# A change to a kernel

A Trainium2 kernel in raw Bass. Each change is traced through the code before it is run; then its result is given, and at the end why.

## The inputs

From the reference program:

~~~python
kernel_name = 'mk_xattn_ffn_d4_seqx_r8_2c2b5d'
~~~

The reference program's inputs, by name, type and shape:

~~~text
x: float32 [2, 512, 128]
ctx_1024: float32 [2, 77, 128]
mask_Bx16xSxS2_bk1: bool [2, 16, 512, 77]
L0_xattn_gamma_media: float32 [128]
L0_xattn_beta_media: float32 [128]
L0_xattn_gamma_lat: float32 [128]
L0_xattn_beta_lat: float32 [128]
L0_xattn_Wq: float32 [128, 1024]
L0_xattn_bq: float32 [1024]
L0_xattn_Wkv: float32 [128, 2048]
L0_xattn_bkv: float32 [2048]
L0_xattn_Wo: float32 [1024, 128]
L0_xattn_bo: float32 [128]
L0_ffn_Wr: float32 [128, 8]
L0_ffn_br: float32 [8]
L0_ffn_W1: float32 [8, 128, 256]
L0_ffn_b1: float32 [8, 256]
L0_ffn_W2: float32 [8, 256, 128]
L0_ffn_b2: float32 [8, 128]
L1_xattn_Wq: float32 [128, 128]
L1_xattn_Wk: float32 [128, 128]
L1_xattn_Wv: float32 [128, 128]
L1_xattn_Wp: float32 [128, 128]
L1_xattn_bp: float32 [128]
L1_ffn_weight: float32 [128, 128]
L1_ffn_aux_weight1: float32 [128, 128]
L1_ffn_aux_weight2: float32 [128, 128]
L1_ffn_bias: float32 [128]
L2_xattn_Wq: float32 [128, 128]
L2_xattn_bq: float32 [128]
L2_xattn_Wk: float32 [128, 128]
L2_xattn_bk: float32 [128]
L2_xattn_Wv: float32 [128, 128]
L2_xattn_bv: float32 [128]
L2_xattn_Wo: float32 [128, 128]
L2_xattn_bo: float32 [128]
L2_ffn_clip_x: float32 [1]
L2_ffn_clip_down: float32 [1]
L2_ffn_w_gate: float32 [352, 128]
L2_ffn_w_up: float32 [352, 128]
L2_ffn_w_down: float32 [128, 352]
L3_xattn_Wq: float32 [128, 128]
L3_xattn_bq: float32 [128]
L3_xattn_Wk: float32 [128, 128]
L3_xattn_bk: float32 [128]
L3_xattn_Wv: float32 [128, 128]
L3_xattn_bv: float32 [128]
L3_xattn_Wo: float32 [128, 128]
L3_xattn_bo: float32 [128]
L3_ffn_w_gate: float32 [384, 128]
L3_ffn_w_up: float32 [384, 128]
L3_ffn_w_down: float32 [128, 384]
~~~

## The kernel

This version passes the check below. Parts that the changes do not touch are left out, as marked.

~~~python
from contextlib import ExitStack
import concourse.bass as bass
from concourse import mybir
ALU = mybir.AluOpType
ACT = mybir.ActivationFunctionType
AX = mybir.AxisListType
F32 = mybir.dt.float32
BF16 = mybir.dt.bfloat16
U8 = mybir.dt.uint8
F32R = mybir.dt.float32r
P = 128
B = 2
NT = 8
TPB = NT // B
# ... lines 15 to 19 left out
        self.engine, self.semaphore, self.made = engine, semaphore, 0
    def add(self, instruction):
        instruction.then_inc(self.semaphore, 1)
        self.made += 1
    def settle(self):
        self.engine.wait_ge(self.semaphore, self.made)
def build(nc, a, out):
    S = a["x"].shape[1]
    D = a["x"].shape[2]
    NC = a["ctx_1024"].shape[1]
    H0 = a["L0_xattn_Wq"].shape[1] // D
    NK = S + NC
    NCH = TPB + 1
    U0 = H0 * B
    SC0 = float(D) ** -0.5
    E, _, F1 = a["L0_ffn_W1"].shape
    FT = F1 // P
    SC1 = 16 ** -0.5
    HM = a["mask_Bx16xSxS2_bk1"].shape[1]
# ... lines 39 to 46 left out
    I2 = a["L2_ffn_w_gate"].shape[0]
    I3 = a["L3_ffn_w_gate"].shape[0]
# ... lines 49 to 51 left out
    assert D == P and S == TPB * P
    with ExitStack() as ctx:
        def sb(name, shape, dt=F32):
            return ctx.enter_context(nc.sbuf_tensor(name, shape, dt))
        def sem(name):
            return ctx.enter_context(nc.semaphore(name))
        bank = ctx.enter_context(nc.psum_tensor("bank", [P, 8, 512], F32))
        x = sb("x_residual", [P, NT, D])
        ident = sb("ident", [P, P])
        ones = sb("ones", [P, P])
        minus_half = sb("minus_half", [P, 16])
        xn = sb("xn", [P, NT, D])
        xnT = sb("xnT", [P, B, S])
# ... lines 65 to 70 left out
        ctxT = sb("ctxT", [P, B, NC])
        ctx_stats = sb("ctx_stats", [NC, B, 6])
        ctx_meanvar = sb("ctx_meanvar", [NC, B, 2])
# ... lines 74 to 84 stand in the diff
        kv_lat = [sb(f"kv_lat_{n}", [P, NT, D], F32R) for n in ("hi", "lo")]
        kv_ctx = [sb(f"kv_ctx_{n}", [NC, B, D], F32R) for n in ("hi", "lo")]
        VROWS = ["L0_xattn_bq", "bv0", "L0_ffn_b1", "L2_xattn_bq", "L2_xattn_bk", "L3_xattn_bq", "L3_xattn_bk",
                 "L2_xattn_bv", "L3_xattn_bv"]
        vsrc = {n: a[n] for n in VROWS if n != "bv0"}
        vsrc["bv0"] = a["L0_xattn_bkv"][H0 * D:]
        vsrc["L0_ffn_b1"] = a["L0_ffn_b1"].rearrange("e f -> (e f)")
        vrow, nrow = {}, 0
        for n in VROWS:
            k = vsrc[n].shape[0] // D
            vrow[n] = (nrow, k)
            nrow += k
        FIRST = 2 * H0
# ... lines 98 to 100 left out
        bq0_scaled = sb("bq0_scaled", [P, H0])
        bv0_wide = sb("bv0_wide", [P, 2, P])
        shared = sb("shared", [P, 4 * H0 * D + B * TPB * NK])
        wq0 = shared[:, 0:H0 * D]
        wkv0 = shared[:, H0 * D:3 * H0 * D]
        wo0 = shared[:, 3 * H0 * D:4 * H0 * D].rearrange("p (h d) -> p h d", h=H0)
        wT0 = sb("wT0", [P, 2, 3, P])
        ab0 = sb("ab0", [P, H0, 2 * P + 1])
        a_now = [sb(f"a_now_{n}", [P, P], F32R) for n in ("hi", "lo")]
        qT = [sb(f"qT_{n}", [P, B, S], F32R) for n in ("hi", "lo")]
        at = 4 * H0 * D
        prob = [shared[:, at + b * TPB * NK:at + (b + 1) * TPB * NK].rearrange("p (i k) -> p i k", i=TPB)
                for b in range(B)]
        SLOT = (0, 1, 2, 0, 1)
        probT = [sb(f"probT_{n}", [P, 3, S], F32R) for n in ("hi", "lo")]
        queries = sb("queries", [P, B, S])
# ... lines 117 to 122 left out
        w1_now = [part[:].rearrange("p c s -> p (c s)")[:, 0:2 * F1].rearrange("p (n f) -> p n f", n=2)
                  for part in probT]
# ... lines 125 to 141 left out
        hT = sb("hT", [P, 2, FT, B, S])
# ... lines 143 to 157 left out
        turned = hT[:].rearrange("p a j b s -> p (a j b s)")[:, 0:B * S].rearrange("p (b s) -> p b s", b=B)
# ... lines 159 to 161 left out
        assert NT * HM * NC // 4 <= 3 * H0 * D
# ... lines 163 to 192 left out
        val, at = late(0, IT, B, S)
        val2, at = late(at, IT, B, S)
        tanh_out = shared[:, at:at + 2 * S].rearrange("p (n s) -> p n s", n=2)
        silu = shared[:, at + 2 * S:at + 4 * S].rearrange("p (n s) -> p n s", n=2)
        t3 = hT[:].rearrange("p a j b s -> p (a j b s)")[:, 0:IT * B * S].rearrange("p (i b s) -> p i b s", i=IT, b=B)
        w1_half = w1[:].rearrange("p e f -> p (e f)").bitcast(BF16)
        xqT = w1_half[:, 0:B * S].rearrange("p (b s) -> p b s", b=B)
        hq = w1_half[:, B * S:(1 + IT) * B * S].rearrange("p (i b s) -> p i b s", i=IT, b=B)
# ... lines 201 to 215 left out
        wn3 = sb("wn3", [P, 3 * IT * 4, 32])
        wmax3 = sb("wmax3", [P, 3 * IT * 4])
# ... lines 218 to 224 stand in the diff
        h_scale = sb("h_scale", [P, 1])
        h_inv = sb("h_inv", [P, 1])
# ... lines 227 to 235 left out
        in_x = [sem("in_x0"), sem("in_x1")]
        in_ctx = sem("in_ctx")
# ... lines 238 to 244 stand in the diff
        pool_step = sem("pool_step")
        ctx_var_ok = sem("ctx_var_ok")
# ... lines 247 to 250 left out
        xn_ok = sem("xn_ok")
# ... lines 252 to 254 left out
        cT_ok = sem("cT_ok")
        vcol_in_psum = sem("vcol_in_psum")
        vcol_ok = sem("vcol_ok")
        bv_wide_ok = sem("bv_wide_ok")
        bv_used = sem("bv_used")
# ... lines 260 to 264 left out
        bias0_ok = sem("bias0_ok")
# ... lines 266 to 268 left out
        cT_lo_ok = sem("cT_lo_ok")
# ... lines 270 to 277 left out
        kvT_hi_ok = [sem("kvT_hi_ok0"), sem("kvT_hi_ok1")]
        kvT_lo_ok = [sem("kvT_lo_ok0"), sem("kvT_lo_ok1")]
# ... lines 280 to 346 left out
        w2T_ok = sem("w2T_ok")
        w3T_in_psum = sem("w3T_in_psum")
# ... lines 349 to 357 stand in the diff
        gu_up_ok = sem("gu_up_ok")
        gu_silu_ok = sem("gu_silu_ok")
# ... lines 360 to 377 left out
        HALF = (NK // 2 + 3) // 4 * 4
        def chunk_keys(c):
            return P if c < TPB else NC
        def scores0(i):
            pair = bank[:, 2 * (i % 2):2 * (i % 2) + 2, :].rearrange("p b n -> p (b n)")
            return pair[:, S - HALF:S - HALF + NK]
        PT_BANK = ((4, 5, 4, 5, 4), (5, 4, 5, 4, 5))
        def wait_from(eng, semaphore, count):
            if not isinstance(count, int) or count > 0:
                eng.wait_ge(semaphore, count)
        def slot_free(eng, u, c):
            wait_from(eng, pv_done, NCH * u + c + 1 - (2, 2, NCH, 3, 3)[c])
        def run_heads(eng, step):
# ... lines 391 to 396 left out
            with eng.Fori(2, H0 - 1) as h:
                head(h)
            head(H0 - 1, True)
        def from_unit(n, u):
            return not isinstance(u, int) or u >= n
        def keep_warm(at, count):
            for _ in range(count):
                nc.tensor.matmul(bank[:, at, :].rearrange("p (n m) -> p n m", n=4), ones[:],
                                 ones[:].unsqueeze(1).to_broadcast([P, 4, P]), start=True, stop=True)
        def split_matmul(out, lhsT, rhs, first=True, last=True):
            nc.tensor.matmul(out, lhsT[HI], rhs[HI], start=first, stop=False)
            nc.tensor.matmul(out, lhsT[HI], rhs[LO], start=False, stop=False)
# ... lines 409 to 428 stand in the diff
                    .then_inc(in_vec, 16)
            sp.dma_start(w1[:], a["L0_ffn_W1"].rearrange("e h f -> h e f")).then_inc(in_moe, 16)
            sp.dma_start(w2[:], a["L0_ffn_W2"].rearrange("e (j p) o -> p e j o", p=P)).then_inc(in_moe, 16)
            sp.dma_start(wr[:], a["L0_ffn_Wr"]).then_inc(in_moe, 16)
            sp.dma_start(br[:], a["L0_ffn_br"].partition_broadcast(P)).then_inc(in_moe, 16)
            sp.dma_start(b2[:], a["L0_ffn_b2"]).then_inc(in_moe, 16)
            for n, name in ((L1Q, "xattn_Wq"), (L1K, "xattn_Wk"), (L1V, "xattn_Wv"), (L1P, "xattn_Wp"),
                            (L1F, "ffn_weight"), (L1A, "ffn_aux_weight1"), (L1B, "ffn_aux_weight2")):
                sp.dma_start(l1w[:, n, :], a["L1_" + name]).then_inc(in_l1, 16)
            sp.dma_start(bp1[:], a["L1_xattn_bp"].partition_broadcast(P)).then_inc(in_l1, 16)
            sp.dma_start(fbias1[:], a["L1_ffn_bias"].partition_broadcast(P)).then_inc(in_l1, 16)
            for n in range(2):
                for m, name in enumerate(("Wq", "Wk", "Wv", "Wo")):
                    sp.dma_start(w16[:, n, m, :], a[f"L{n + 2}_xattn_{name}"]).then_inc(in_l16[n], 16)
                sp.dma_start(bo16[:, n, :], a[f"L{n + 2}_xattn_bo"].partition_broadcast(P)).then_inc(in_l16[n], 16)
            for m, name in enumerate(("gate", "up")):
                w = a["L2_ffn_w_" + name]
                sp.dma_start(wn2[:, m, 0:2 * P].rearrange("p (i d) -> p i d", i=2),
                             w[0:2 * P, :].rearrange("(i p) d -> p i d", p=P)).then_inc(in_f2, 16)
                sp.dma_start(wn2[0:rows2[2], m, 2 * P:3 * P], w[2 * P:I2, :]).then_inc(in_f2, 16)
                sp.dma_start(wn3[:, 4 * IT * m:4 * IT * (m + 1), :].rearrange("p (i b) k -> p i (b k)", i=IT),
                             a["L3_ffn_w_" + name].rearrange("(i p) d -> p i d", p=P)).then_inc(in_f3, 16)
            sp.dma_start(wn2[:, 2, 0:I2], a["L2_ffn_w_down"]).then_inc(in_f2, 16)
            sp.dma_start(wn3[:, 8 * IT:12 * IT, :].rearrange("p b k -> p (b k)"), a["L3_ffn_w_down"])\
                .then_inc(in_f3, 16)
            sp.dma_start(clip[:, 0:1], a["L2_ffn_clip_x"].partition_broadcast(P)).then_inc(in_f2, 16)
            sp.dma_start(clip[:, 1:2], a["L2_ffn_clip_down"].partition_broadcast(P)).then_inc(in_f2, 16)
            sp.wait_ge(wT_in_psum, H0)
            for t in range(NT):
                b, i = t // TPB, t % TPB
                sp.dma_start(maskb[:, t, :].rearrange("p (h k) -> p h k", h=HM),
                             a["mask_Bx16xSxS2_bk1"][b, :, i * P:(i + 1) * P, :].rearrange("h p k -> p h k"))\
                    .then_inc(in_mask, 16)
            sp.wait_ge(x_final, 1)
            sp.dma_start(out.rearrange("b (t p) d -> p b t d", p=P),
                         x[:].rearrange("p (b t) d -> p b t d", b=B)).then_inc(out_done, 16)
            sp.wait_ge(out_done, 16)
        @block.gpsimd
        def _(pool):
            own = Steps(pool, pool_step)
            nc.gpsimd.memset(ones[:], 1.0).then_inc(const_made, 1)
            nc.gpsimd.memset(minus_half[:], -0.5).then_inc(const_made, 1)
            own.add(nc.gpsimd.memset(ident[:], 0.0))
            own.settle()
            nc.gpsimd.affine_select(out=ident[:], in_=ident[:], compare_op=ALU.not_equal, fill=1.0, base=0,
# ... lines 474 to 478 left out
            for b in range(B):
                c = slice(TPB * b, TPB * (b + 1))
# ... lines 481 to 492 left out
            if NK % 2:
                for part in kvT:
                    nc.gpsimd.memset(part[:, :, NK:NK + 1].bitcast(F32), 0.0).then_inc(pad_ok, 1)
# ... lines 496 to 504 left out
            pool.wait_ge(bias0_ok, 1)
            pool.wait_ge(xn_ok, NT)
# ... lines 507 to 520 left out
            pool.wait_ge(cT_ok, 2)
# ... lines 522 to 533 left out
            def add_bias(k, bias):
                pool.wait_ge(xn_ok, NT * (k + 1))
                nc.gpsimd.tensor_tensor(x[:], x[:], bias.unsqueeze(1).to_broadcast([P, NT, D]), ALU.add)\
                    .then_inc(x_biased, 1)
            def whole_weights2():
# ... lines 539 to 553 left out
                nc.gpsimd.tensor_scalar(diag_down[:], ident[:], wscale2[:, 6:7], None, ALU.mult).then_inc(wq2_ok, 1)
            def whole_weights3(m):
# ... lines 556 to 563 left out
                nc.gpsimd.tensor_tensor(w, w, wscale3[:, c].unsqueeze(2).to_broadcast([P, 4 * IT, 32]), ALU.mult)\
                    .then_inc(wq3_ok, 1)
            for h in range(1, H0):
# ... lines 567 to 571 left out
            def spread_kv(n):
                pool.wait_ge(kv16_ok, 3 * (n + 1))
                if n:
                    pool.wait_ge(s16_in_psum, NT)
                for b in range(B):
                    nc.gpsimd.tensor_tensor(k_blocks[:, b], k16T[:, n, b, :].unsqueeze(1).to_broadcast([P, HM, NC]),
                                            head_of_row[:].unsqueeze(2).to_broadcast([P, HM, NC]), ALU.mult)\
                        .then_inc(kv16_spread, 1)
                    half = half_of_row[:].unsqueeze(1)
                    by_pair = v_pair[:, n, b, :].rearrange("p (c h d) -> p c h d", c=NPAIR, h=2)
                    for hd in range(2):
                        nc.gpsimd.tensor_scalar(va_pair[:, n, b, :, hd, 0:DH], by_pair[:, :, hd, :],
                                                half_of_row[:, hd:hd + 1], None, ALU.mult).then_inc(kv16_spread, 1)
                    nc.gpsimd.tensor_copy(va_pair[:, n, b, :, :, DH], half.to_broadcast([P, NPAIR, 2]))\
                        .then_inc(kv16_spread, 1)
                    by_head = v_left[:, n, b, :].rearrange("p (h d) -> p h d", h=HM)
                    for g in range(2):
                        nc.gpsimd.tensor_tensor(va_left[:, n, b, LH * g:LH * (g + 1), 0:DH],
                                                by_head[:, LH * g:LH * (g + 1), :],
                                                left_of_row[:].unsqueeze(2).to_broadcast([LP, LH, DH]), ALU.mult)\
                            .then_inc(kv16_spread, 1)
                        nc.gpsimd.tensor_copy(va_left[:, n, b, LH * g:LH * (g + 1), DH], left_of_row[:])\
                            .then_inc(kv16_spread, 1)
            def less_maximum(t, n):
                pool.wait_ge(max16_ok, NT * n + t + 1)
                nc.gpsimd.tensor_tensor(s16[:, t % 2], s16[:, t % 2],
                                        neg_max16[:, t % 2, :].unsqueeze(2).to_broadcast([P, HM, NC]), ALU.add)\
# ... lines 599 to 602 left out
            def expert_weights(e, side):
                one = slice(e, e + 1)
                wait_from(pool, h_in_psum, FT * B * (e - 1))
                nc.gpsimd.tensor_copy(w1_now[HI][:, side:side + 1, :], w1[:, one, :]).then_inc(w1_upper_ok, 1)
                pool.wait_ge(w1_upper_ok, e + 1)
                nc.gpsimd.tensor_tensor(w1_now[LO][:, side:side + 1, :], w1[:, one, :],
                                        w1_now[HI][:, side:side + 1, :].bitcast(F32), ALU.subtract)\
# ... lines 610 to 617 left out
            spread_kv(0)
# ... lines 619 to 621 left out
            for t in range(NT):
# ... lines 623 to 630 left out
                own.add(nc.gpsimd.tensor_scalar(spoil, keep16[:], -1.0, 3e38, ALU.add, ALU.mult))
                own.settle()
# ... lines 633 to 640 stand in the diff
                pool.wait_ge(gu_up_ok, n + 1)
                nc.gpsimd.tensor_tensor(val[0:r, i, b, :], val[0:r, i, b, :], silu[0:r, n % 2, :], ALU.mult)\
# ... lines 643 to 647 left out
            inverse_root(7)
        @block.tensor
# ... lines 650 to 656 stand in the diff
                    nc.tensor.transpose(bank[:, 6, b * P:b * P + NC], ctx_norm[:, b, :], ident[0:NC, 0:NC])
                for b in range(B):
                    last = nc.tensor.transpose(bank[:, 6, (B + b) * P:(B + b) * P + NC], ctx_tok[:, b, :],
                                               ident[0:NC, 0:NC])
                last.then_inc(cT_in_psum, 1)
                for t in range(NT):
                    pe.wait_ge(xn_ok, t + 1)
                    nc.tensor.transpose(bank[:, 4 + t // TPB, (t % TPB) * P:(t % TPB + 1) * P], xn[:, t, :], ident[:])\
                        .then_inc(xT_in_psum, 1)
            for h in range(H0 + 1):
# ... lines 667 to 675 stand in the diff
                        last = nc.tensor.transpose(bank[:, h % 2, n * P:(n + 1) * P], w, ident[:])
                    last.then_inc(wT_in_psum, 1)
                if h == 1:
# ... lines 679 to 684 stand in the diff
                    rb = 2 + g % 2
                    pe.wait_ge(wT_ok, g + 1)
# ... lines 687 to 689 left out
                    nc.tensor.matmul(bank[:, rb, P:2 * P], wT0[:, g % 2, 2, :], wo0[:, g, :], start=True, stop=True)
                    nc.tensor.matmul(bank[:, rb, 2 * P:2 * P + 1], wT0[:, g % 2, 1, :], bq0_scaled[:, g:g + 1],
# ... lines 692 to 702 stand in the diff
                    .then_inc(q_in_psum, 1)
            def scores(u, b, i):
# ... lines 705 to 708 left out
                q = [part[:, b, i * P:(i + 1) * P] for part in qT]
                wide = NK + NK % 2
                left, right = bank[:, first, S - HALF:S], bank[:, first + 1, 0:wide - HALF]
                for stationary, moving in ((HI, HI), (HI, LO), (LO, HI)):
                    begin, end = stationary == moving, stationary == LO
                    nc.tensor.matmul(left, q[stationary], kvT[moving][:, b, 0:HALF], start=begin, stop=end)
                    last = nc.tensor.matmul(right, q[stationary], kvT[moving][:, b, HALF:wide], start=begin, stop=end)
                last.then_inc(scores_ok, 1)
            def transpose_chunk(u, b, c):
# ... lines 718 to 721 left out
                for i in range(TPB):
                    last = nc.tensor.transpose(bank[0:n, PT_BANK[b][c], i * P:(i + 1) * P],
                                               prob[b][:, i, c * P:c * P + n], ident[:])
                last.then_inc(pT_in_psum, 1)
            def attend(u, b, c):
# ... lines 727 to 730 left out
                kv = [kv_lat[m][:, TPB * b + c, :] if c < TPB else kv_ctx[m][:, b, :] for m in (HI, LO)]
                split_matmul(bank[:, 6, :], kv, [part[0:n, SLOT[c], :] for part in probT], c == 0, c == NCH - 1)\
# ... lines 733 to 758 left out
            pe.wait_ge(wT_ok, H0)
            nc.tensor.transpose(bank[:, 1, 0:nrow - FIRST], vec_rows[:], ident[0:nrow - FIRST, 0:nrow - FIRST])\
# ... lines 761 to 768 stand in the diff
            pe.wait_ge(pad_ok, 2)
            pe.wait_ge(vcol_ok, 5)
            keep_warm(5, 2)
            run_heads(pe, step)
            def l1_products(n):
                if n == 0:
                    pe.wait_ge(in_l1, 16 * 9)
                    pe.wait_ge(prob_ok, TPB * U0)
                    nc.tensor.transpose(bank[:, 0, 0:P], l1w[:, L1Q, :], ident[:])
                    nc.tensor.transpose(bank[:, 0, P:2 * P], l1w[:, L1F, :], ident[:])
# ... lines 779 to 799 left out
            output(H0 - 1, 0, U0)
            attend(U0 - 1, B - 1, NCH - 1)
            output(H0 - 1, B - 1, U0)
            def norm_transposes(k, quantised=None):
                for t in range(NT):
                    if quantised is None:
                        pe.wait_ge(xn_ok, NT * k + t + 1)
                    else:
                        pe.wait_ge(xq_ok, B * quantised + t // TPB + 1)
                    nc.tensor.transpose(bank[:, 4 + t // TPB, (t % TPB) * P:(t % TPB + 1) * P], xn[:, t, :], ident[:])\
# ... lines 810 to 815 left out
            keep_warm(6, 3)
            norm_transposes(1)
            keep_warm(6, 1)
            normed(1)
            def hidden(e, side):
                pe.wait_ge(w1_now_ok, e + 1)
                for j in range(FT):
                    for b in range(B):
                        n = j * B + b
                        if isinstance(e, int) and e == 0:
# ... lines 826 to 829 left out
                        split_matmul(bank[:, n, :], [part[:, side, j * P:(j + 1) * P] for part in w1_now],
                                     [part[:, b, :] for part in qT]).then_inc(h_in_psum, 1)
            def expert_out(e, side):
                for b in range(B):
                    pe.wait_ge(h_ok, FT * B * e + FT * B)
                    if isinstance(e, int) and e == 0:
# ... lines 836 to 853 left out
            for t in range(NT):
                last = nc.tensor.transpose(bank[0:E, 4 + t // TPB, (t % TPB) * P:(t % TPB + 1) * P],
                                           gate[:, t, :], ident[:])
# ... lines 857 to 889 left out
                                            start=True, stop=True)
                last.then_inc(kv16_in_psum, 1)
# ... lines 892 to 902 stand in the diff
                    pe.wait_ge(xnT_b_ok[b], k)
                    nc.tensor.matmul(bank[:, 6 + b, :], w16[:, n, WQ, :], xnT[:, b, :], start=True, stop=True)\
# ... lines 905 to 916 left out
                def transposes(t):
# ... lines 918 to 923 left out
                    for c in range(NPAIR):
                        last = nc.tensor.transpose(bank[:, 4 + c // 4, (c % 4) * P:(c % 4 + 1) * P],
                                                   p16[:, z, 2 * PK * c:2 * PK * (c + 1)], ident[:])
                    last.then_inc(p16T_in_psum, 1)
                    for g in range(2):
                        first = HM * PK + LP * g
                        last = nc.tensor.transpose(bank[0:LP, 6, g * P:(g + 1) * P], p16[:, z, first:first + LP],
                                                   ident[:])
# ... lines 932 to 948 left out
                keep_warm(4, 1)
# ... lines 950 to 953 left out
                for t in range(NT + 1):
                    if t + 2 < NT:
                        scores(t + 2)
                    elif t > NT - 2:
                        pe.wait_ge(s16_taken, NT * (n + 1))
                        keep_warm(0, 2)
# ... lines 960 to 964 left out
                keep_warm(3, 1)
                for t in range(NT):
                    pe.wait_ge(o16_ok, NT * n + t + 1)
                    last = nc.tensor.transpose(bank[:, t // TPB, (t % TPB) * P:(t % TPB + 1) * P], o16[:, t, :],
                                               ident[:])
# ... lines 970 to 1015 left out
            nc.tensor.matmul(bank[:, 3, 0:P], ones[:], diag_down[:], start=True, stop=True).then_inc(w2T_in_psum, 1)
            keep_warm(5, 3)
# ... lines 1018 to 1021 left out
            for m in range(3):
                for i in range(IT):
                    last = nc.tensor.transpose(bank[:, m, i * P:(i + 1) * P], w3[:, m, i, :], ident[:])
            last.then_inc(w3T_in_psum, 1)
            keep_warm(5, 6)
            global_max(0, 1)
            norm_transposes(5, 0)
            keep_warm(6, 1)
# ... lines 1030 to 1051 left out
            keep_warm(3, 3)
            attention16(1, 6)
            keep_warm(5, 5)
            global_max(2, 1)
            norm_transposes(7, 1)
            keep_warm(6, 1)
# ... lines 1058 to 1069 left out
            keep_warm(0, 8)
            global_max(5, 1)
            keep_warm(0, 3)
# ... lines 1073 to 1080 left out
        def _(act):
            xs = a["x"].rearrange("b (t p) d -> b p t d", p=P)
            act.dma_start(ctx_tok[:], a["ctx_1024"].rearrange("b k d -> k b d")).then_inc(in_ctx, 16)
            for b in range(B):
                act.dma_start(x[:, TPB * b:TPB * (b + 1), :], xs[b]).then_inc(in_x[b], 16)
# ... lines 1086 to 1091 stand in the diff
                    if h >= 2:
                        act.wait_ge(ab_in_psum, h - 1)
                    nc.scalar.activation(wT0[:, h % 2, :, :],
                                         bank[:, h % 2, 0:3 * P].rearrange("p (n m) -> p n m", n=3), ACT.Copy)\
                        .then_inc(wT_ok, 1)
                if h == 0:
                    act.wait_ge(vcol_in_psum, 1)
                    nc.scalar.activation(vec_cols[:, 0:FIRST], bank[:, 6, 0:FIRST], ACT.Copy).then_inc(vcol_ok, 1)
                    nc.scalar.activation(bq0_scaled[:], bank[:, 6, 0:H0], ACT.Copy, scale=SC0).then_inc(vcol_ok, 1)
                    act.wait_ge(vcol_ok, 2)
                    act.wait_ge(const_made, 1)
                if h < H0:
                    if h >= 2:
                        act.wait_ge(bv_used, h - 1)
                    col = vrow["bv0"][0] + h
                    nc.scalar.activation(bv0_wide[:, h % 2, :], ones[:], ACT.Identity, scale=vec_cols[:, col:col + 1])\
# ... lines 1108 to 1112 left out
                if h == H0:
                    act.wait_ge(cT_in_psum, 1)
                    cT = bank[:, 6, :].rearrange("p (n b k) -> p n b k", n=2, b=B)
                    nc.scalar.activation(kvT[HI][:, :, S:NK], cT[:, 0, :, 0:NC], ACT.Copy).then_inc(cT_ok, 1)
                    nc.scalar.activation(ctxT[:], cT[:, 1, :, 0:NC], ACT.Copy).then_inc(cT_ok, 1)
                    for b in range(B):
                        act.wait_ge(xT_in_psum, TPB * (b + 1))
                        nc.scalar.activation(kvT[HI][:, b, 0:S], bank[:, 4 + b, :], ACT.Copy).then_inc(kvT_hi_ok[b], 1)
            def query(h, b):
# ... lines 1122 to 1129 left out
                nc.scalar.activation(qT[HI][:, b, :], q_full, ACT.Copy).then_inc(q_hi_ok, 1)
# ... lines 1131 to 1137 left out
            def evacuate(u, b, c):
# ... lines 1139 to 1141 left out
                nc.scalar.activation(probT[HI][0:n, SLOT[c], :], bank[0:n, PT_BANK[b][c], :], ACT.Copy)\
# ... lines 1143 to 1178 left out
            act.wait_ge(ab_ok, H0)
# ... lines 1180 to 1192 left out
            for b in range(B):
                act.wait_ge(xnT_b_ok[b], 1)
                nc.scalar.activation(qT[HI][:, b, :], xnT[:, b, :], ACT.Copy).then_inc(xn_hi_ok, 1)
# ... lines 1196 to 1257 left out
            for b in range(B):
                act.wait_ge(s1_ok, b + 1)
                part = s1[:, TPB * b:TPB * (b + 1), :]
                nc.scalar.activation(part, part, ACT.Exp, scale=SC1).then_inc(p1_ok, 1)
# ... lines 1262 to 1268 left out
            for b in range(B):
                act.wait_ge(tanh_in_ok, b + 1)
                part = tanh_in[:, TPB * b:TPB * (b + 1), :]
                nc.scalar.activation(part, part, ACT.Tanh).then_inc(tanh_ok, 1)
# ... lines 1273 to 1306 left out
            for b in range(B):
                for i in range(IT):
                    n = IT * b + i
                    for m, to in enumerate((val2, val)):
# ... lines 1311 to 1336 left out
        def _(dve):
# ... lines 1338 to 1346 left out
            def layer_stats(b):
# ... lines 1348 to 1354 left out
                c = slice(TPB * b, TPB * (b + 1))
# ... lines 1356 to 1359 left out
            dve.wait_ge(ctx_rstd_ok, 1)
            for b in range(B):
# ... lines 1362 to 1372 stand in the diff
                for t in range(TPB * b, TPB * (b + 1)):
                    own.add(nc.vector.tensor_scalar(xn[:, t, :], x[:, t, :], meanvar[:, t, 0:1], rstd[:, t:t + 1],
# ... lines 1375 to 1393 stand in the diff
                nc.vector.tensor_copy(kv_lat[HI][:, c, :], xn[:, c, :]).then_inc(kv_lat_ok, 1)
                dve.wait_ge(kv_lat_ok, 2 * b + 1)
                nc.vector.tensor_tensor(kv_lat[LO][:, c, :], xn[:, c, :], kv_lat[HI][:, c, :].bitcast(F32),
                                        ALU.subtract)\
                    .then_inc(kv_lat_ok, 1)
            dve.wait_ge(ctx_norm_ok, 1)
            nc.vector.tensor_copy(kv_ctx[HI][:], ctx_norm[:]).then_inc(kv_lat_ok, 1)
# ... lines 1401 to 1408 stand in the diff
                nc.vector.tensor_reduce(neg_max[:, b, i:i + 1], scores0(i), AX.X, ALU.max, negate=True)\
                    .then_inc(max_ok, 1)
            def evacuate(u, b, c):
                n = chunk_keys(c)
                dve.wait_ge(pT_hi_ok, NCH * u + c + 1)
                nc.vector.tensor_tensor(probT[LO][0:n, SLOT[c], :], bank[0:n, PT_BANK[b][c], :],
                                        probT[HI][0:n, SLOT[c], :].bitcast(F32), ALU.subtract).then_inc(pT_lo_ok, 1)
            def query(u, b):
                dve.wait_ge(q_hi_ok, u + 1)
                nc.vector.tensor_tensor(qT[LO][:, b, :], q_full, qT[HI][:, b, :].bitcast(F32), ALU.subtract)\
# ... lines 1419 to 1435 left out
            def row_max(to, src, axis=AX.X):
# ... lines 1437 to 1449 left out
            def weight_scales3():
                dve.wait_ge(in_f3, 16 * 3)
                own.add(nc.vector.tensor_reduce(wmax3[:], wn3[:], AX.X, ALU.max, apply_absolute_value=True))
# ... lines 1453 to 1456 left out
            def step(h, b, c, last):
# ... lines 1458 to 1468 left out
                if c == TPB and isinstance(u, int) and u == 1:
                    weight_scales2()
                if c == TPB and isinstance(u, int) and u == B + 1:
# ... lines 1472 to 1479 left out
            def layer_norm(k, result):
                def normalise(b):
                    dve.wait_ge(rstd_ok, B * k + b + 1)
                    for t in range(TPB * b, TPB * (b + 1)):
                        nc.vector.tensor_scalar(xn[:, t, :], x[:, t, :], meanvar[:, t, 0:1], rstd[:, t:t + 1],
                                                ALU.subtract, ALU.mult).then_inc(xn_ok, 1)
# ... lines 1486 to 1535 left out
            nc.vector.tensor_tensor(top_diff[:], top[1][:], top[0][:], ALU.subtract).then_inc(diff_ok, 1)
# ... lines 1537 to 1574 left out
            for b in range(B):
                dve.wait_ge(s1_in_psum, b + 1)
                src = bank[:, b, 0:TPB * NC].rearrange("p (i k) -> p i k", i=TPB)
                own.add(nc.vector.tensor_reduce(neg_max1[:, TPB * b:TPB * (b + 1)], src, AX.X, ALU.max, negate=True))
                own.settle()
                nc.vector.tensor_tensor(batch(s1, b), src,
                                        neg_max1[:, TPB * b:TPB * (b + 1)].unsqueeze(2).to_broadcast([P, TPB, NC]),
                                        ALU.add).then_inc(s1_ok, 1)
            for b in range(B):
                dve.wait_ge(p1_ok, b + 1)
                own.add(nc.vector.tensor_reduce(sum1[:, TPB * b:TPB * (b + 1)], batch(s1, b), AX.X, ALU.add))
# ... lines 1586 to 1588 left out
            for b in range(B):
                dve.wait_ge(o1_in_psum, b + 1)
                nc.vector.tensor_tensor(turned[:, b, :].rearrange("p (c i) -> p i c", i=TPB),
                                        bank[:, 4 + b, :].rearrange("p (i c) -> p i c", i=TPB),
                                        inv1[:, TPB * b:TPB * (b + 1)].unsqueeze(2).to_broadcast([P, TPB, D]),
# ... lines 1594 to 1598 left out
            for b in range(B):
                dve.wait_ge(res_in_psum, B + b + 1)
                nc.vector.tensor_tensor(batch(tanh_in, b), bank[:, 6 + b, :].rearrange("p (i d) -> p i d", i=TPB),
                                        fbias1[:].unsqueeze(1).to_broadcast([P, TPB, D]), ALU.add)\
# ... lines 1603 to 1607 left out
            def attention16(n, k, result):
# ... lines 1609 to 1613 left out
                for t in range(NT + LAG):
# ... lines 1615 to 1626 left out
                    if t >= LAG:
# ... lines 1628 to 1639 left out
                        nc.vector.tensor_tensor(o16[:, t - LAG, :].rearrange("p (h d) -> p h d", h=HM), o[:, :, 0:DH],
                                                inv16[:, y, :].unsqueeze(2).to_broadcast([P, HM, DH]), ALU.mult)\
                            .then_inc(o16_ok, 1)
                    if t < NT:
                        dve.wait_ge(s16_taken, m + 1)
                        if m >= 2 and n == 0:
                            dve.wait_ge(spoil16_ok, m - 1)
                        nc.vector.tensor_reduce(neg_max16[:, z, :], s16[:, z], AX.X, ALU.max, negate=True)\
# ... lines 1648 to 1658 stand in the diff
            attention16(0, 4, result3)
            dve.wait_ge(clip_tanh_ok, 1)
            scalars(clip_sig[:], clip_sig[:], 0.5, 0.5, ALU.mult, ALU.add)
            layer_norm(5, lambda b: add_result(2, b))
            dve.wait_ge(xn_ok, NT * 6)
            row_max(pmax[:, 0:1], xn[:], AX.XY).then_inc(pmax_ok, 1)
# ... lines 1665 to 1668 left out
            for b in range(B):
                scalars(batch(xn, b), batch(xn, b), x_inv[:], RNE, ALU.mult, ALU.add)
                nc.vector.tensor_scalar(batch(xn, b), batch(xn, b), RNE + 127, RNE - 128, ALU.min, ALU.max)\
# ... lines 1672 to 1696 left out
            row_max(pmax[:, 0:1], unit_max[:, 0, :]).then_inc(pmax_ok, 1)
# ... lines 1698 to 1709 left out
            def result5(b):
                dve.wait_ge(res_in_psum, B * 3 + b + 1)
                own.add(nc.vector.tensor_tensor(batch(tanh_in, b),
                                                bank[:, 6 + b, :].rearrange("p (i d) -> p i d", i=TPB),
                                                down_scale[:].unsqueeze(1).to_broadcast([P, TPB, D]), ALU.mult))
# ... lines 1715 to 1725 left out
            dve.wait_ge(xn_ok, NT * 8)
            row_max(pmax[:, 0:1], xn[:], AX.XY).then_inc(pmax_ok, 1)
# ... lines 1728 to 1743 left out
            row_max(pmax[:], unit_max[:]).then_inc(pmax_ok, 1)
# ... lines 1745 to 1765 left out
            row_max(pmax[:, 0:1], unit_max[:, 0, 0:B]).then_inc(pmax_ok, 1)
# ... lines 1767 to 1782 left out
            row_max(pmax[:, 0:1], unit_max[:, 0, 0:B]).then_inc(pmax_ok, 1)
# ... lines 1784 to 1813 left out
~~~

## The check

Each version is built for the chip and then run in the instruction-level simulator with its race detector on. The run must end, and the outputs must be finite and agree with the reference within bounds. A version can fail by a data race, a semaphore race, a deadlock, NaN or inf, wrong values, a read of memory that it has not written, or a refusal by the build. The simulator fills memory that was never written with NaN and refuses most reads of bytes that still belong to an earlier tile.

## Change 1, to the kernel above

~~~diff
--- before.py
+++ after.py
@@ -74,11 +74,7 @@
         ctx_var_eps = sb("ctx_var_eps", [NC, B])
         ctx_rstd = sb("ctx_rstd", [NC, B])
         ctx_norm = sb("ctx_norm", [NC, B, D])
-        gamma_ctx = sb("gamma_ctx", [NC, D])
-        beta_ctx = sb("beta_ctx", [NC, D])
-        gamma_lat = sb("gamma_lat", [P, D])
-        beta_lat = sb("beta_lat", [P, D])
-        bo0 = sb("bo0", [P, D])
+        norm_rows = sb("norm_rows", [1, 5, D])
         out_bias0 = sb("out_bias0", [P, D])
         HI, LO = range(2)
         kvT = [sb(f"kvT_{n}", [P, B, NK + NK % 2], F32R) for n in ("hi", "lo")]
@@ -218,7 +214,7 @@
         wscale3 = sb("wscale3", [P, 3 * IT * 4])
         winv3 = sb("winv3", [P, 3 * IT * 4])
         pmax = sb("pmax", [P, 2])
-        gmax_row = sb("gmax_row", [1, 2])
+        gmax = sb("gmax", [P, 2])
         unit_max = sb("unit_max", [P, 2, IT * B])
         x_scale = sb("x_scale", [P, 1])
         x_inv = sb("x_inv", [P, 1])
@@ -238,7 +234,8 @@
         in_vec0 = sem("in_vec0")
         in_vec = sem("in_vec")
         in_norm = sem("in_norm")
-        in_w0 = [sem(f"in_w0_{n}") for n in range(2)]
+        norm_in_psum = sem("norm_in_psum")
+        in_w0 = [sem(f"in_w0_{n}") for n in range(H0 // 2)]
         const_made = sem("const_made")
         ident_made = sem("ident_made")
         dve_step = sem("dve_step")
@@ -349,9 +346,7 @@
         w3T_ok = sem("w3T_ok")
         xq_ok = sem("xq_ok")
         pmax_ok = sem("pmax_ok")
-        pmaxT_in_psum = sem("pmaxT_in_psum")
-        gmax_ok = sem("gmax_ok")
-        gmax_in_psum = sem("gmax_in_psum")
+        pmax_in_psum = sem("pmax_in_psum")
         c_ok = sem("c_ok")
         gu_in_psum = sem("gu_in_psum")
         gu_tanh_ok = sem("gu_tanh_ok")
@@ -409,20 +404,15 @@
             return nc.tensor.matmul(out, lhsT[LO], rhs[HI], start=False, stop=last)
         @block.sync
         def _(sp):
-            half = H0 // 2
-            for n in range(2):
-                c = slice(n * half * D, (n + 1) * half * D)
-                v = slice((H0 + n * half) * D, (H0 + (n + 1) * half) * D)
+            few = 2
+            for n in range(H0 // few):
+                c = slice(n * few * D, (n + 1) * few * D)
+                v = slice((H0 + n * few) * D, (H0 + (n + 1) * few) * D)
                 sp.dma_start(wq0[:, c], a["L0_xattn_Wq"][:, c]).then_inc(in_w0[n], 16)
                 sp.dma_start(wkv0[:, c], a["L0_xattn_Wkv"][:, c]).then_inc(in_w0[n], 16)
                 sp.dma_start(wkv0[:, v], a["L0_xattn_Wkv"][:, v]).then_inc(in_w0[n], 16)
-                sp.dma_start(wo0[:, n * half:(n + 1) * half, :],
+                sp.dma_start(wo0[:, n * few:(n + 1) * few, :],
                              a["L0_xattn_Wo"][c, :].rearrange("(h d) n -> d h n", d=D)).then_inc(in_w0[n], 16)
-                if n == 0:
-                    for dst, name in ((gamma_ctx, "L0_xattn_gamma_media"), (beta_ctx, "L0_xattn_beta_media"),
-                                      (gamma_lat, "L0_xattn_gamma_lat"), (beta_lat, "L0_xattn_beta_lat"),
-                                      (bo0, "L0_xattn_bo")):
-                        sp.dma_start(dst[:], a[name].partition_broadcast(dst.shape[0])).then_inc(in_norm, 16)
             for n in VROWS[2:]:
                 r, k = vrow[n]
                 sp.dma_start(vec_rows[r - FIRST:r - FIRST + k, :], vsrc[n].rearrange("(r d) -> r d", d=D))\
@@ -633,8 +623,8 @@
                 own.add(nc.gpsimd.tensor_scalar(spoil, spoil, 3e38, None, ALU.mult))
                 own.settle()
                 nc.gpsimd.tensor_tensor(spoil, spoil, keep16[:], ALU.mult).then_inc(spoil16_ok, 1)
+            spread_kv(1)
             inverse_root(5)
-            spread_kv(1)
             for n in range(IT * B):
                 b, i, r = n // IT, n % IT, rows2[n % IT]
                 pool.wait_ge(gu_silu_ok, n + 1)
@@ -650,7 +640,7 @@
         def _(pe):
             pe.wait_ge(ident_made, 1)
             pe.wait_ge(const_made, 2)
-            keep_warm(5, 5)
+            keep_warm(5, 4)
             def keys_transposes():
                 pe.wait_ge(ctx_norm_ok, 1)
                 for b in range(B):
@@ -667,9 +657,7 @@
                 if h < H0:
                     c = slice(h * D, (h + 1) * D)
                     v = slice((H0 + h) * D, (H0 + h + 1) * D)
-                    if h == H0 // 2:
-                        keep_warm(5, 2)
-                    pe.wait_ge(in_w0[2 * h // H0], 64)
+                    pe.wait_ge(in_w0[h // 2], 64)
                     if h >= 2:
                         pe.wait_ge(wT_ok, h - 1)
                     for n, w in enumerate((wq0[:, c], wkv0[:, c], wkv0[:, v])):
@@ -679,6 +667,9 @@
                     pe.wait_ge(in_vec0, 32)
                     nc.tensor.transpose(bank[:, 6, 0:FIRST], vec_rows0[:], ident[0:FIRST, 0:FIRST])\
                         .then_inc(vcol_in_psum, 1)
+                    pe.wait_ge(in_norm, 16 * 5)
+                    nc.tensor.matmul(bank[:, 5, :], ones[0:1, :], norm_rows[:, 0:4, :].rearrange("o n d -> o (n d)"),
+                                     start=True, stop=True).then_inc(norm_in_psum, 1)
                     pe.wait_ge(vcol_ok, 2)
                 if h:
                     g = h - 1
@@ -692,11 +683,15 @@
                                      start=True, stop=True).then_inc(ab_in_psum, 1)
                     pe.wait_ge(bv_wide_ok, g + 1)
                     nc.tensor.matmul(bank[:, 7, 0:D], bv0_wide[:, g % 2, :], wo0[:, g, :],
-                                     start=(g == 0), stop=(g == H0 - 1)).then_inc(bv_used, 1)
+                                     start=(g == 0), stop=False).then_inc(bv_used, 1)
+            nc.tensor.matmul(bank[:, 7, 0:D], ones[0:1, :], norm_rows[:, 4, :], start=False, stop=True)\
+                .then_inc(bv_used, 1)
             keys_transposes()
             def query(h, b):
                 u = B * h + b
                 pe.wait_ge(a_now_ok, h + 1)
+                if isinstance(u, int) and u < B:
+                    pe.wait_ge(kvT_lo_ok[b], 1)
                 wait_from(pe, o_added, u - 3)
                 wait_from(pe, q_full_ok, u)
                 split_matmul(bank[:, 7, :], [part[:] for part in a_now], [part[:, b, 0:S] for part in kvT])\
@@ -761,8 +756,7 @@
                 .then_inc(vcol_in_psum, 1)
             pe.wait_ge(bias0_ok, 1)
             pe.wait_ge(ab_ok, H0)
-            for b in range(B):
-                pe.wait_ge(kvT_lo_ok[b], 1)
+            keep_warm(0, 2)
             query(0, 0)
             pe.wait_ge(cT_lo_ok, 1)
             pe.wait_ge(kv_lat_ok, 2 * (B + 1))
@@ -892,11 +886,9 @@
             def global_max(j, count):
                 pe.wait_ge(pmax_ok, j + 1)
                 for c in range(count):
-                    last = nc.tensor.transpose(bank[0:1, 7, c * P:(c + 1) * P], pmax[:, c:c + 1], ident[:])
-                last.then_inc(pmaxT_in_psum, 1)
-                pe.wait_ge(gmax_ok, j + 1)
-                nc.tensor.matmul(bank[:, 7, 2 * P:2 * P + count], ones[0:1, :], gmax_row[:, 0:count],
-                                 start=True, stop=True).then_inc(gmax_in_psum, 1)
+                    last = nc.tensor.matmul(bank[:, 7, c * P:(c + 1) * P], pmax[:, c:c + 1].to_broadcast([P, P]),
+                                            ident[:], start=True, stop=True)
+                last.then_inc(pmax_in_psum, 1)
             def attention16(n, k):
                 norm_transposes(k)
                 def queries_of(b):
@@ -1086,6 +1078,9 @@
             for n in VROWS[:2]:
                 r, k = vrow[n]
                 act.dma_start(vec_rows0[r:r + k, :], vsrc[n].rearrange("(r d) -> r d", d=D)).then_inc(in_vec0, 16)
+            for n, name in enumerate(("gamma_media", "beta_media", "gamma_lat", "beta_lat", "bo")):
+                act.dma_start(norm_rows[:, n, :], a["L0_xattn_" + name].rearrange("(r d) -> r d", d=D))\
+                    .then_inc(in_norm, 16)
             for h in range(H0 + 1):
                 if h < H0:
                     act.wait_ge(wT_in_psum, h + 1)
@@ -1362,11 +1357,13 @@
                 own.add(nc.vector.tensor_scalar(ctx_norm[:, b, :], ctx_tok[:, b, :], ctx_meanvar[:, b, 0:1],
                                                 ctx_rstd[:, b:b + 1], ALU.subtract, ALU.mult))
             own.settle()
-            dve.wait_ge(in_norm, 16 * 5)
+            dve.wait_ge(norm_in_psum, 1)
+            gamma_ctx, beta_ctx = bank[0:NC, 5, 0:D], bank[0:NC, 5, D:2 * D]
+            gamma_lat, beta_lat = bank[:, 5, 2 * D:3 * D], bank[:, 5, 3 * D:4 * D]
             own.add(nc.vector.tensor_tensor(ctx_norm[:], ctx_norm[:],
-                                            gamma_ctx[:].unsqueeze(1).to_broadcast([NC, B, D]), ALU.mult))
-            own.settle()
-            nc.vector.tensor_tensor(ctx_norm[:], ctx_norm[:], beta_ctx[:].unsqueeze(1).to_broadcast([NC, B, D]),
+                                            gamma_ctx.unsqueeze(1).to_broadcast([NC, B, D]), ALU.mult))
+            own.settle()
+            nc.vector.tensor_tensor(ctx_norm[:], ctx_norm[:], beta_ctx.unsqueeze(1).to_broadcast([NC, B, D]),
                                     ALU.add).then_inc(ctx_norm_ok, 1)
             for b in range(B):
                 dve.wait_ge(rstd_ok, b + 1)
@@ -1375,19 +1372,11 @@
                                                     ALU.subtract, ALU.mult))
                 own.settle()
                 part = xn[:, TPB * b:TPB * (b + 1), :]
-                own.add(nc.vector.tensor_tensor(part, part, gamma_lat[:].unsqueeze(1).to_broadcast([P, TPB, D]),
+                own.add(nc.vector.tensor_tensor(part, part, gamma_lat.unsqueeze(1).to_broadcast([P, TPB, D]),
                                                 ALU.mult))
                 own.settle()
-                for t in range(TPB * b, TPB * (b + 1)):
-                    nc.vector.tensor_tensor(xn[:, t, :], xn[:, t, :], beta_lat[:], ALU.add).then_inc(xn_ok, 1)
-            dve.wait_ge(cT_ok, 2)
-            cT = bank[:, 6, :].rearrange("p (n b k) -> p n b k", n=2, b=B)
-            nc.vector.tensor_tensor(kvT[LO][:, :, S:NK], cT[:, 0, :, 0:NC],
-                                    kvT[HI][:, :, S:NK].bitcast(F32), ALU.subtract).then_inc(cT_lo_ok, 1)
-            for b in range(B):
-                dve.wait_ge(kvT_hi_ok[b], 1)
-                nc.vector.tensor_tensor(kvT[LO][:, b, 0:S], bank[:, 4 + b, :], kvT[HI][:, b, 0:S].bitcast(F32),
-                                        ALU.subtract).then_inc(kvT_lo_ok[b], 1)
+                nc.vector.tensor_tensor(part, part, beta_lat.unsqueeze(1).to_broadcast([P, TPB, D]), ALU.add)\
+                    .then_inc(xn_ok, TPB)
             dve.wait_ge(xn_ok, NT)
             for b in range(B):
                 c = slice(TPB * b, TPB * (b + 1))
@@ -1401,8 +1390,17 @@
             dve.wait_ge(kv_lat_ok, 2 * B + 1)
             nc.vector.tensor_tensor(kv_ctx[LO][:], ctx_norm[:], kv_ctx[HI][:].bitcast(F32), ALU.subtract)\
                 .then_inc(kv_lat_ok, 1)
-            dve.wait_ge(bv_used, H0)
-            nc.vector.tensor_tensor(out_bias0[:], bank[:, 7, 0:D], bo0[:], ALU.add).then_inc(bias0_ok, 1)
+            dve.wait_ge(bv_used, H0 + 1)
+            nc.vector.tensor_copy(out_bias0[:], bank[:, 7, 0:D]).then_inc(bias0_ok, 1)
+            dve.wait_ge(cT_ok, 2)
+            cT = bank[:, 6, :].rearrange("p (n b k) -> p n b k", n=2, b=B)
+            for b in range(B):
+                dve.wait_ge(kvT_hi_ok[b], 1)
+                nc.vector.tensor_tensor(kvT[LO][:, b, 0:S], bank[:, 4 + b, :], kvT[HI][:, b, 0:S].bitcast(F32),
+                                        ALU.subtract).then_inc(kvT_lo_ok[b], 1)
+                if b == 0:
+                    nc.vector.tensor_tensor(kvT[LO][:, :, S:NK], cT[:, 0, :, 0:NC],
+                                            kvT[HI][:, :, S:NK].bitcast(F32), ALU.subtract).then_inc(cT_lo_ok, 1)
             def maximum(u, b, i):
                 dve.wait_ge(scores_ok, TPB * u + i + 1)
                 wait_from(dve, prob_ok, TPB * (u - 1))
@@ -1648,11 +1646,11 @@
                             .then_inc(max16_ok, 1)
                 dve.wait_ge(x_biased, 3 + n)
             def global_max(j, count):
-                dve.wait_ge(pmaxT_in_psum, j + 1)
-                columns = bank[0:1, 7, 0:count * P].rearrange("p (c q) -> p c q", c=count)
-                nc.vector.tensor_reduce(gmax_row[:, 0:count], columns, AX.X, ALU.max).then_inc(gmax_ok, 1)
-                dve.wait_ge(gmax_in_psum, j + 1)
-                return bank[:, 7, 2 * P:2 * P + count]
+                dve.wait_ge(pmax_in_psum, j + 1)
+                columns = bank[:, 7, 0:count * P].rearrange("p (c q) -> p c q", c=count)
+                own.add(nc.vector.tensor_reduce(gmax[:, 0:count], columns, AX.X, ALU.max))
+                own.settle()
+                return gmax[:, 0:count]
             def scalars(to, src, s1, s2, op0, op1):
                 own.add(nc.vector.tensor_scalar(to, src, s1, s2, op0, op1))
                 own.settle()
~~~

### Trace

1. Hunks in order.
- SBUF: five broadcast norm tiles become `norm_rows` [1, 5, D].
- SBUF: `gmax_row` [1, 2] becomes `gmax` [P, 2].
- Semaphores: adds `norm_in_psum`; `in_w0` has H0//2 entries; three max semaphores become `pmax_in_psum`.
- SP: weights arrive two heads at a time; the norm loads leave this queue.
- Pool: `spread_kv(1)` goes before `inverse_root(5)`.
- PE start: `keep_warm(5, 4)`; the mid-loop `keep_warm(5, 2)` goes; the wait becomes `in_w0[h // 2]`.
- PE at h == 1: one matmul puts four norm rows into bank 5. The bank 7 group gains a last matmul, which increments `bv_used`.
- PE `query`: waits `kvT_lo_ok[b]` for u < B. The loop waiting on both batches before `query(0, 0)` is replaced by `keep_warm(0, 2)`.
- PE `global_max`: a broadcast matmul into bank 7.
- ACT: five norm DMAs.
- DVE: gamma and beta come from bank 5; `xn_ok` steps by TPB; the `kvT[LO]` work moves behind the bias copy, batch 0 first, then context, then batch 1.
- DVE `global_max`: reduces bank 7 into `gmax`.

2. Weight loads. With `few = 2`, n = 0 fills heads 0 and 1 of Wq, both Wkv halves and Wo: four DMAs, 64 counts on `in_w0[0]`. PE at h = 0 and 1 waits `in_w0[0]` at 64, at h = 2 `in_w0[1]`, and at H0-1 the last entry. Every head's slice is covered for even H0. The full count of each semaphore is awaited, which the Trainium skill's DMA page requires. This closes.

3. Norm rows. ACT issues `act.dma_start(norm_rows[:, n, :], ...)` five times, each a [1, D] row, before its head loop. PE waits `in_norm` at 16 * 5 = 80, all landed. The matmul has K = 1, M = 128 and N = 4 * 128 = 512 fp32, exactly one bank. `ones` is ready through `const_made` at 2. Row 4 is read later on the same queue, after that same wait. The rows are written before being read.

4. Could the h == 1 wait on `in_norm` block ACT for ever? ACT at h = 0 needs `vcol_in_psum`, which PE issues just before the wait. The norm DMAs are already queued ahead of ACT's loop. No cycle.

5. Bank 5 as gamma/beta storage. Its reads are the two context operations and two operations per batch. The next PE write there is the t = 4 transpose, behind `pe.wait_ge(xn_ok, t + 1)`, that is 5. `xn_ok` becomes 4 after batch 0 and 8 after batch 1, so 5 is met only when the last `beta_lat` read has completed. The context reads are older: the multiply is settled, and the add is covered by PE's `ctx_norm_ok`. Each `tensor_tensor` has one PSUM and one SBUF input, so the PSUM page's limit of one PSUM tensor input on VectorE holds. Safe here.

6. Bank 7 bias. g = 0 starts, later heads accumulate, and the new matmul with `start=False, stop=True` adds row bo to all 128 partitions: ones times bo. `bv_used` ends at H0 + 1, and DVE waits for exactly that before its copy. PE overwrites bank 7 in `query(0, 0)` only after `bias0_ok`. The sum equals the old one. This closes.

7. DVE reordering and deadlock. DVE now waits `bv_used` before `cT_ok`. PE issues the last `bv_used` matmul before `keys_transposes()`, so nothing there needs the moved subtractions. DVE then waits `cT_ok`, `kvT_hi_ok[0]` and `kvT_hi_ok[1]`, which ACT gives after PE's transposes. No cycle in the printed part.

8. Who now orders the late reads of banks 4, 5 and 6? DVE issues, in order:
- b = 0: `kvT[LO][:, 0, 0:S]` from bank 4, incrementing `kvT_lo_ok[0]`;
- context: from bank 6, incrementing `cT_lo_ok`;
- b = 1: waits `kvT_hi_ok[1]`, then reads `bank[:, 4 + b, :]`, bank 5, incrementing `kvT_lo_ok[1]`.

PE issues `keep_warm(0, 2)`, then `query(0, 0)`, which waits only `kvT_lo_ok[0]` of the two. Then it waits `cT_lo_ok` 1, `kv_lat_ok` 2 * (B + 1) = 6, `pad_ok` 2 and `vcol_ok` 5. Then comes `keep_warm(5, 2)`: two matmuls that overwrite all 512 columns of bank 5.

9. Does any of those waits imply that the b = 1 subtraction is done? `kv_lat_ok` reaches 6 before the bias copy, earlier on DVE. `cT_lo_ok` comes from the instruction just before the b = 1 subtraction. `pad_ok` is Pool's memset. The printed increments of `vcol_ok` are ACT's column copies; its last ones and `a_now_ok`'s writer are in left-out lines, so an indirect order through them cannot be excluded by print alone. No printed line makes one.

10. The removed lines were `for b in range(B): pe.wait_ge(kvT_lo_ok[b], 1)`, which ordered bank 5 for this very warm-up. The replacement for b = 1 sits in `query(0, 1)`, which is inside or after `run_heads`, hence after `keep_warm(5, 2)` on PE's queue. So a TensorE write and a VectorE read of bank 5, all quadrants, have no order between them. The PSUM page says such a pair on one bank and quadrant raises a collision and that the chip does not arbitrate. The overlap is also likely in time: the context and 512-element subtractions follow `kvT_lo_ok[0]`, while PE has only three query matmuls to run.

11. Bank 4 and bank 6 under the same question. Bank 4's reader is awaited by `query(0, 0)`, and bank 6's by `cT_lo_ok`, before any attend. Bank 0 for the new `keep_warm(0, 2)`: its last printed readers are ACT's wT copies, covered by `pe.wait_ge(wT_ok, H0)`. Only bank 5 is left open.

12. `global_max`. Stationary pmax broadcast gives out[m, n] = sum over k of pmax[k] * ident[k, n] = pmax[n] on each partition, so every partition reduces to the maximum. With count 2 the columns are 0:256. `pmax_in_psum` reaches j + 1 per call. DVE settles `gmax` before returning it, and its next pmax write follows that. This closes.

13. `spread_kv(1)` earlier: it waits `kv16_ok` 6 and `s16_in_psum` NT. k_blocks is free after layer 2's scores. Whether the second layer's keys are made before norm 5 is in left-out lines; they depend on the context rather than on that norm. At worst this comes later than step 10.

14. Forecast: the first fault should be the unordered pair on bank 5, `keep_warm(5, 2)` on PE against DVE's `kvT[LO]` subtraction for b = 1, found by the race detector early in layer 0. The remaining doubt is an order hidden in the omitted lines behind `vcol_ok` or `a_now_ok`.

Verdict before the run: it fails with a data race (chance of passing: 17 in 100).

### Result

The version failed with a data race.

~~~text
PsumBankConflict: PSUM bank conflict (core 0): PE WRITE(bank) and the earlier DVE READ(bank) both use PSUM bank 5, partitions 0-31, and nothing orders them: the earlier instruction is DVE instruction #49 and engine PE is only synchronized with DVE instructions through #48.
Prior Instruction I-3524 : DVE TensorTensor wait:S[kvT_hi_ok1]>=1 out=[dt.float32r@kvT_lo_set+590:[[1180, 128], [1, 512]]] in=[dt.float32@bank_set+2560:[[4096, 128], [1, 512]], dt.float32@kvT_hi_set+590:[[1180, 128], [1, 512]]] op=AluOpType.subtract  update:S[kvT_lo_ok1]++1
Current Instruction I-636 :  PE Matmult wait:S[vcol_ok]>=5 out=[dt.float32@bank_set+2560:[[4096, 128], [1, 512]]] in=[dt.float32@ones_set:[[128, 128], [0, 4], [1, 128]], dt.float32@ones_set:[[128, 128], [1, 128]]] start_tensor_calc=True stop_tensor_calc=True tile_size=(128, 128) tile_position=(0, 0) 
~~~

## Trying a fix

Steps 8 to 10 found this: DVE #49 (I-3524) is the batch 1 subtraction reading bank 5, PE I-636 is `keep_warm(5, 2)`, and PE knows DVE only through #48, the context subtraction. The warm-up needs a bank without a pending reader; bank 0 avoids an early batch 1 wait.

~~~diff
--- before.py
+++ after.py
@@ -763,5 +763,5 @@
             pe.wait_ge(pad_ok, 2)
             pe.wait_ge(vcol_ok, 5)
-            keep_warm(5, 2)
+            keep_warm(0, 2)
             run_heads(pe, step)
             def l1_products(n):
~~~

Bank 0 was already overwritten by `keep_warm(0, 2)` before `query(0, 0)`, and no printed reader follows it before the scores, which restart that bank from PE. Bank 5 is next written by probability transposes, whose inputs depend on DVE maxima issued after the subtraction. No semaphore count or space changes. The remaining doubt is a later fault, hidden so far, in the moved `spread_kv(1)` or the new `global_max`. Chance of passing: 85 in 100.

The patched version passed the check.

The run confirms that no unordered pair on bank 5 is left and that bank 0 can take this warm-up; the patched version was not run on a chip. The patch cures the fault: the matmuls now write another bank, with no added wait, so batch 1's subtraction may still overlap the warm-up. Which instruction next writes bank 5 rests partly on left-out lines. The moved `spread_kv(1)` and the new `global_max` passed, but neither was tested alone.

## Why change 1 failed

Before the change, the removed loop over `kvT_lo_ok[b]` made PE wait for both latent subtractions, so the last printed read of each of banks 4 and 5 was over before the warm-up.

The deciding rule is in the Trainium skill's PSUM page: TensorE and VectorE must not access one bank and quadrant at once, and the hardware does not arbitrate. On a chip the result can be wrong (not run): the subtraction can read wrong or already overwritten data, which spoils the low part of batch 1's keys.

The trace in hindsight. The forecast was right, and steps 8 to 10 decided it. The doubt in steps 9 and 14, an order hidden behind `vcol_ok` or `a_now_ok`, is settled by the message, which finds no such order. That the two overlap in time, in step 10, was an estimate; the check needs only the missing order. Step 13 left the order of `spread_kv(1)` to left-out lines; the patched version keeps that move and passed.

To carry over. When a wait on several semaphores is split and part is moved later, list every instruction that the waiting engine now issues before the moved part, warm-up matmuls included, and check that the remaining order covers the other engines' earlier accesses to each PSUM bank and quadrant that these instructions use.
